# A change to a kernel

A Trainium2 kernel in raw Bass. Each change is traced through the code before it is run; then its result is given, and at the end why.

## The inputs

From the reference program:

~~~python
kernel_name = 'mk_adaln_attn_ffn_d2_seqx_r8_00ec2e'
~~~

The reference program's inputs, by name, type and shape:

~~~text
x: float32 [4, 256, 256]
fside_BxSxS_0: float32 [4, 256, 256]
cond_512: float32 [4, 64]
L0_cond_w: float32 [256]
L0_cond_u: float32 [256]
L0_attn_Wq: float32 [256, 256]
L0_attn_bq: float32 [256]
L0_attn_Wk: float32 [256, 256]
L0_attn_bk: float32 [256]
L0_attn_Wv: float32 [256, 256]
L0_attn_bv: float32 [256]
L0_attn_Wo: float32 [256, 256]
L0_attn_bo: float32 [256]
L0_cond2_w: float32 [256]
L0_cond2_u: float32 [256]
L0_ffn_W1: float32 [1024, 256]
L0_ffn_b1: float32 [1024]
L0_ffn_W2: float32 [256, 1024]
L0_ffn_b2: float32 [256]
L1_cond_w: float32 [256]
L1_cond_u: float32 [256]
L1_attn_Wq: float32 [256, 256]
L1_attn_Wk: float32 [256, 256]
L1_attn_Wv: float32 [256, 256]
L1_attn_Wb: float32 [256, 16]
L1_attn_bb: float32 [16]
L1_attn_Wo: float32 [256, 256]
L1_cond2_w: float32 [256]
L1_cond2_u: float32 [256]
L1_ffn_wg: float32 [256, 8]
L1_ffn_fc1_w: float32 [8, 256, 1024]
L1_ffn_fc1_b: float32 [8, 1024]
L1_ffn_fc2_w: float32 [8, 1024, 256]
L1_ffn_fc2_b: float32 [8, 256]
~~~

## The kernel

This version passes the check below. Parts that the changes do not touch are left out, as marked.

~~~python
from contextlib import ExitStack
import numpy as np
import concourse.bass as bass
from concourse import mybir
F32 = mybir.dt.float32
F32R = mybir.dt.float32r
BF16 = mybir.dt.bfloat16
I32 = mybir.dt.int32
ALU = mybir.AluOpType
ACT = mybir.ActivationFunctionType
AX = mybir.AxisListType
P = 128
B, T, D = 4, 256, 256
N = B * T
CT = D // P
H = 16
HD = D // H
HALF = HD // 2
QT = T // P
VW = HD + 1
NW = 2
NV = 3
GH = 4
NG = H // GH
GHS = (4, 2)
NGS = tuple(H // g for g in GHS)
HID = 1024
MT = HID // P
E = 8
CAP = 2 * N // E
TD = 64
NT = N // P
BLK = 32
NB = P // BLK
NS = T // BLK
HQ = 4
Q4 = H // HQ
QP = Q4 // 2
KG = 5
KP = 4
NK = 3
VB = Q4 * HD + Q4
RUNS_Q = ((0, 1), (0, 2), (1, 3), (0, 1))
RUNS_K = ((0, 2), (0, 2), (0, 1), (2, 3))
SROWS = sum(hi - lo for lo, hi in RUNS_Q) * HD
MROWS = SROWS + 2
MASKED = -1e30
NO_KEY = 1e20
TWO_BF16_ONES = float(np.array([0x3F803F80], np.uint32).view(np.float32)[0])
EXP30 = float(np.exp(np.float32(30.0)))
ROUND = 12582912.0
QMAX = 7.0
THRESHOLD = 0.05
SCORE_SCALE = 1.0 / HD ** 0.5
PRODUCTS = ((0, 0), (0, 1), (1, 0))
RINGS = {
# ... lines 57 to 71 left out
BANKS = {"big": ((0, 1, 2), (3, 4, 5)), "mid": ((0, 1), (2, 3)), "small": ((6,), (7,))}
def ring_of(step):
    if (step[0], None) in RINGS:
        return RINGS[step[0], None]
    return RINGS.get((step[0], step[1] if len(step) > 1 else None))
def group_blocks(g):
    return {0: (7,), 1: (0, 6), 2: (1, 5), 3: (2, 4), 4: (3,)}[g]
def later_blocks(g):
    return {0: (0,), 1: (1, 6), 2: (2, 5), 3: (3, 4)}[g]
def spread(chain, ahead):
    o = []
    for i, unit in enumerate(chain):
        o += [unit] + ahead[i * len(ahead) // len(chain):(i + 1) * len(ahead) // len(chain)]
    return o
def make_order():
    def groups(kind, layer, b):
        n = {"kscores": KG, "kprobs": KP}.get(kind, NGS[layer])
        return [(kind, layer, b, j) for j in range(n)]
# ... lines 90 to 114 left out
    def keys_then_queries(b):
        return [("proj", 1, b, 1), ("split", 1, b, 1), ("proj", 1, b, 0), ("split", 1, b, 0)]
    o += [("requant", 0), ("gate", 2, 0)] + keys_then_queries(0) + [("qload", 0), ("vproj", 0), ("requant", 1), ("gate", 2, 1)]
    o += keys_then_queries(1) + [("qload", 1), ("vproj", 1), ("requant", 2), ("requant", 3), ("gate", 2, 2)]
    o += groups("kscores", 1, 0) + [("kmax", 1, 0)] + groups("scores", 1, 0)[:4] + [("kdiag", 0), ("den", 0), ("blocks", 0)]
    o += groups("kprobs", 1, 0) + groups("scores", 1, 0)[4:] + [("minus", 1, 0), ("max", 1, 0)]
    o += groups("kscores", 1, 1) + [("kmax", 1, 1)] + keys_then_queries(2)
    o += groups("probs", 1, 0) + [("qload", 2), ("kdiag", 1)] + groups("kprobs", 1, 1) + [("vproj", 2)]
    def one_each(steps):
        return [[step] for step in steps]
    def queries(b):
        return one_each(groups("scores", 1, b)) + [[("minus", 1, b), ("max", 1, b)]]
    def out(b):
        return [[("oT", 1, b)], [("wo", 1, b), ("gate", 3, b)]]
    p1, p2, p3 = (one_each(groups("probs", 1, b)) for b in range(1, B))
    ahead = [queries(1) + one_each(groups("kscores", 1, 2)) + [[("kmax", 1, 2)], [("gate", 2, 3)], [("proj", 1, 3, 1), ("split", 1, 3, 1)],
                                                             [("proj", 1, 3, 0), ("split", 1, 3, 0)], [("vproj", 3)], [("kdiag", 2)]],
             [[("otr", 1, 0)]] + p1[:3] + [[("oT", 1, 0)]] + p1[3:6] + out(0)[1:] + p1[6:] + [[("qload", 3)]]
             + one_each(groups("kscores", 1, 3)) + [[("kmax", 1, 3)]] + queries(2)[:4] + [[("kdiag", 3)]] + queries(2)[4:],
             [[("otr", 1, 1)]] + p2[:3] + [[("oT", 1, 1)]] + p2[3:6] + out(1)[1:] + p2[6:] + queries(3),
             [[("otr", 1, 2)]] + p3[:3] + [[("oT", 1, 2)]] + p3[3:6] + out(2)[1:] + p3[6:]]
    for b in range(B):
        solve = [[("inverse", b)] + ([("den", b + 1), ("blocks", b + 1)] if b + 1 < B else []) + [("solve", b, 0, 0), ("solve", b, 0, 1)]]
        for s in range(1, NS):
            solve += [[(kind, b, s - (kind == "update"), half) for half in range(2)] for kind in ("update", "solve")]
        o += sum(spread(solve, ahead[b]), [])
        if b + 2 < B:
            o += groups("kprobs", 1, b + 2)[:3]
        o += [("pv", 1, b)]
        if b + 2 < B:
            o += groups("kprobs", 1, b + 2)[3:]
    o += [("otr", 1, B - 1)] + sum(out(B - 1), [])
    o += [("route",)] + [("ytok", i) for i in range(B)] + [("choice", 0), ("rank", 0), ("choice", 1), ("rank", 1)]
    o += [("xtok", i) for i in range(B)]
    o += [("wsplit", 0, 0), ("wsplit", 0, 1), ("wsplit", 1, 0), ("wsplit", 1, 1), ("dispT", 0), ("up", 0, 0), ("dispT", 1), ("hsplit", 0, 0), ("up", 0, 1)]
    for e in range(E - 2):
        o += [("hsplit", e, 1), ("wsplit", e + 2, 0), ("up", e + 1, 0), ("dispT", e + 2), ("hsplit", e + 1, 0), ("down", e),
              ("wsplit", e + 2, 1), ("up", e + 1, 1)]
    o += [("hsplit", E - 2, 1), ("up", E - 1, 0), ("hsplit", E - 1, 0), ("down", E - 2), ("up", E - 1, 1), ("hsplit", E - 1, 1),
          ("down", E - 1)]
    o += [("early", t) for t in range(NT)] + [("late", t) for t in range(NT)]
    return o
ORDER = make_order()
def lag(order):
    o, held, solving = [], [], False
    for step in order:
        chain = step[0] in ("inverse", "update", "solve", "den", "blocks")
        if step[0] == "inverse":
            solving = True
        if solving and not chain:
            if step[0:2] == ("gate", 2):
                o.append(step)
                continue
            if step[0] == "minus" or step[0] == "kscores" and step[3] == KG - 1:
                o += held + [step]
                held = []
                continue
            if ring_of(step) and any(ring_of(h) for h in held):
                o += held
                held = []
            held.append(step)
            continue
        o.append(step)
        if step[0] == "solve" and step[2] == NS - 1 or not solving:
            solving = solving and step[-1] == 0
        if step[0] in ("update", "solve") and step[-1] == 1 or not solving:
            o += held
            held = []
    return o + held
DVE_ORDER = lag(ORDER)
# ... lines 185 to 189 left out
    for step in ORDER:
# ... lines 191 to 196 left out
        before = {}
# ... lines 198 to 200 left out
        after = {}
# ... lines 202 to 208 left out
USE = count_rings()
NUMBER = {}
for _step in ORDER:
    NUMBER[_step] = sum(1 for s in NUMBER if s[0] == _step[0])
CONSTS = {"ident": P, "tri": P, "ones": P, "cos": T, "sin": CT * T, "masks": 4 * P, "rev": E,
          "trash": 2 * NT}
CONST_W = sum(CONSTS.values())
CONST_AT = {}
# ... lines 217 to 220 left out
COLS = {"w": 4 * CT, "u": 4 * CT, "bq": CT, "bk": CT, "bo": CT, "b1": MT, "b2": CT, "fb1": E * MT}
COL_W = sum(COLS.values())
COL_AT = {}
# ... lines 224 to 227 left out
PARTS_W = 2 * 2 * (CT * HID + MT * D + MT * CAP + CT * CAP)
def program(nc, d):
    with ExitStack() as ctx:
        def sem(name):
            return ctx.enter_context(nc.semaphore(name))
        words = (nc.sbuf_usable_end - nc.sbuf_base) // 4 - 16
        with nc.sbuf_tensor("arena", [P, words], F32) as arena:
            pass
        ctx.enter_context(nc.sbuf_tensor("below_parts", [P, words - PARTS_W], F32))
        psum = ctx.enter_context(nc.psum_tensor("psum", [P, 8, 512], F32))
        top = [0]
        def take(n, at=None):
            if at is None:
                at, top[0] = top[0], top[0] + n
                assert top[0] <= words, (top[0], words)
            return arena[:, at:at + n]
        def v3(ap, a):
            return ap.rearrange("p (a b) -> p a b", a=a)
# ... lines 246 to 252 left out
        QK, KQ, QK_STRICT, KQ_STRICT = range(4)
# ... lines 254 to 260 left out
        G = [v3(take(CT * N), CT) for _ in range(2)]
        wq, wk, wo = (v3(take(CT * D), CT) for _ in range(3))
        wvb_flat = take(CT * HQ * VB)
        wv = v3(wvb_flat[:, 0:CT * D], CT)
        wvb = wvb_flat.rearrange("p (c q n) -> p c q n", c=CT, q=HQ)
        wgate = v3(wvb_flat[:, 0:CT * E], CT)
        th = v3(take(CT * T), CT)
# ... lines 268 to 280 left out
        uaug = uflat[:, 0:QT * H * VW].rearrange("p (t h e) -> p t h e", t=QT, h=H)
        vz = [f[:, 0:NS * Q4 * HD].rearrange("p (s q e) -> p s q e", s=NS, q=Q4) for f in vflat]
        prob = take(H * (T + P)).rearrange("p (h t) -> p h t", h=H)
        otok = v3(take(QT * D), QT)
# ... lines 285 to 293 left out
        w1 = v3(take(CT * HID), CT)
        w2 = v3(take(MT * D), MT)
        e_end = top[0]
        top[0] = r2
        later = [[take(Q4 * (T - (s + 1) * BLK)).rearrange("p (q i) -> p q i", q=Q4) for s in range(NS - 1)]
                 for _ in range(2)]
        ublk = take(NS * Q4 * BLK).rearrange("p (s q e) -> p s q e", s=NS, q=Q4)
        diag = take(BLK * BLK)
        blkA = take(BLK * BLK)
        blkX = take(BLK * BLK)
        blkT = take(BLK * BLK // 4)
        invT = [take(BLK * BLK) for _ in range(2)]
        cT = take(BLK)
        beta = [take(NS * Q4) for _ in range(2)]
        ncc = [take(NS * Q4) for _ in range(B)]
        nbias = take(NS * Q4)
        stack["k", 2] = take(H * T // 2).bitcast(BF16).rearrange("p (h t) -> p h t", h=H)
        vz.append(take(NS * Q4 * HD).rearrange("p (s q e) -> p s q e", s=NS, q=Q4))
        zz = c_["masks"][:, 0:Q4 * HD].rearrange("p (q e) -> p q e", q=Q4)
        accn = c_["masks"][:, P:P + Q4 * BLK].rearrange("p (q e) -> p q e", q=Q4)
        top[0] = max(top[0], e_end)
        def oraw(layer, b):
            return v3(oraw0 if layer == 0 else invT[b % 2], 4)
        top_all = top[0]
        top[0] = r1
        fcw = [(v3(take(CT * HID), CT), v3(take(MT * D), MT)) for _ in range(NW)]
        b2b = v3(G[0].rearrange("p a b -> p (a b)"), E)
        ytok_flat = take(NT * D)
        ytok = v3(ytok_flat, NT)
        xtok = v3(take(NT * D), NT)
        dtok = [v3(ytok_flat[:, i * 2 * D:(i + 1) * 2 * D], 2) for i in range(2)]
        eo = [v3(ytok_flat[:, i * 2 * D:(i + 1) * 2 * D], 2) for i in range(2, 4)]
        got = [v3(fcw[0][i].rearrange("p a b -> p (a b)"), NT) for i in range(2)]
        outt = v3(fcw[1][0].rearrange("p a b -> p (a b)"), NT)
        rt = take(24 * NT * E)
        idx = take(4 * NT).bitcast(I32)
        assert top[0] <= words - PARTS_W, (top[0], words, PARTS_W, r1)
        top[0] = max(top[0], top_all)
        def parts_of(name, rows, n):
            return [[ctx.enter_context(nc.sbuf_tensor(f"{name}_{which}_parts{i}", [P, rows, n], F32R))
                     for which in ("first", "second")] for i in range(2)]
        w_parts = [parts_of("fc1", CT, HID), parts_of("fc2", MT, D)]
        h_parts = parts_of("hidden", MT, CAP)
# ... lines 337 to 341 left out
        def tern_tmp(i):
            return v3(tern_flat, (CT, MT)[i])
        def x_count(g, b):
            return (g - 1) * B + b + 1
        def stack_of(name, layer, b):
            return b % (NK if layer and name == "k" else 2)
        def stack_count(name, layer, b):
            loads = [(l, i) for l in range(layer + 1) for i in range(B) if (l, i) <= (layer, b) and (l or name != "kq")
                     and stack_of(name, l, i) == stack_of(name, layer, b)]
            return 16 * len(RUNS_Q) * len(loads)
        def row_count(name, layer, b):
            n = b // 2 + 1
            if layer and name == "q":
                n += B // 2
            return 16 * n * (1 if name == "q" else HQ)
        R = {}
        rt_at = [0]
        def ra(n):
            rt_at[0] += n
            return rt[:, rt_at[0] - n:rt_at[0]]
        for k in ("logit", "exp", "score", "score2", "t1"):
            R[k] = ra(NT * E)
        for k in ("oh", "pre"):
            R[k] = [ra(NT * E) for _ in range(2)]
        for k in ("mx", "sum", "rec"):
            R[k] = ra(NT)
        for k in ("m", "key", "gate", "pos", "valid", "slot", "tmp", "base"):
            R[k] = [ra(NT) for _ in range(2)]
        idx_s = [idx[:, s * NT:(s + 1) * NT] for s in range(2)]
        idx_g = [idx[:, (2 + s) * NT:(3 + s) * NT] for s in range(2)]
        def big(slot, bank):
            return psum[:, 3 * slot + bank, :]
        def wide(slot):
            return psum[:, 3 * slot:3 * slot + 2, :]
        def pair(slot):
            return psum[:, 2 * slot:2 * slot + 2, :]
        def two(layer, slot):
            return pair(slot) if layer else wide(slot)
        def one(layer, slot):
            return two(layer, slot)[:, 0, :]
        def heads_of(layer, slot):
            if layer:
                return (pair(slot)[:, 0, :].rearrange("p (h t) -> p h t", h=GHS[1]),
                        pair(slot)[:, 1, 0:GHS[1] * P].rearrange("p (h t) -> p h t", h=GHS[1]))
            return (wide(slot).rearrange("p a (h t) -> p (a h) t", h=2),
                    big(slot, 2).rearrange("p (h t) -> p h t", h=GH))
        def block_cols(slot, most, n):
            at = 0 if n == most else 2 * most
            return pair(slot)[:, :, at:at + 2 * n].rearrange("p a (q n) -> p a q n", q=QP)
        def score_cols(slot, g, s):
            return block_cols(slot, T - g * BLK, (s + 1) * BLK)
        def later_cols(slot, g, s):
            return block_cols(slot, T - (g + 1) * BLK, T - (s + 1) * BLK)
        def acc(half):
            return psum[:, 4 + half, :].rearrange("p (q i) -> p q i", q=QP)
        def single(slot):
            return psum[:, 6 + slot, :]
        loaded = {k: sem(f"loaded_{k}") for k in
                  ("columns", "const", "cond", "fs", "fs_rest", "x", "att0", "tern", "beta", "wv1", "att1")}
        written = {r: sem(f"{r}_psum_written") for r in BANKS}
        freed = {(r, s, e): sem(f"{r}_slot{s}_freed_by_{e}")
# ... lines 403 to 413 left out
        nbias_ready = sem("minus_max_ready")
        gate_ready = sem("gate_ready")
        tanh_ready = sem("tanh_ready")
        gated = sem("gated")
        x_ready = sem("x_ready")
        parts_ready = [sem(f"{n}_parts_ready") for n in ("q", "k")]
        stacked = {(o, p): sem(f"stacked_{o}{p}") for o in ("q", "k", "kq") for p in range(NK if o == "k" else 2)}
        parts_stored = [sem(f"{n}_parts_stored") for n in ("q", "k")]
        mparts_ready = {k: sem(f"{k}_parts_ready") for k in ("max", "kmax")}
        mrows = {(o, p): sem(f"max_rows_{o}{p}") for o in ("q", "kq") for p in range(2)}
        tern_in = sem("ternary_abs")
        tern_max = sem("ternary_max")
        tern_sum = sem("ternary_sums")
        tern_abs = sem("ternary_absolute")
        tern_cnt = sem("ternary_counts")
        w_first = sem("expert_weight_first_parts")
        w_second = [sem(f"expert_fc{i + 1}_second_parts") for i in range(2)]
        h_whole = sem("expert_hidden_activated")
        tern_ready = sem("ternary_ready")
        amax_in, amax_out = sem("quant_max_in"), sem("quant_max_out")
        blocks_ready = sem("blocks_ready")
        inv_ready = sem("inverses_ready")
        invT_ready = sem("inverses_T_ready")
        z_ready = sem("rhs_ready")
        acc_written = sem("updates_written")
        pad_ready = sem("zero_columns_ready")
        u_moved = sem("solution_moved")
        zeroed = sem("zero_rows_ready")
        disp_zero = sem("dispatch_zeroed")
        logits_exp_in, logits_exp = sem("logits_in"), sem("logits_exp")
        choice_ready = sem("choice_ready")
        rt_ready = sem("indices_ready")
        scattered = sem("scattered")
        gather_ready = sem("gather_indices_ready")
        w_loaded = [sem(f"expert_weights_{i}") for i in range(NW)]
        b2_loaded = sem("expert_bias_loaded")
        dtok_loaded = [sem(f"dispatched_{i}") for i in range(2)]
        eo_stored = [sem(f"expert_out_stored_{i}") for i in range(2)]
        gathered = [[sem(f"gathered_{k}_{t}") for t in range(NT)] for k in ("early", "late")]
        out_ready = sem("out_ready")
        stored = sem("out_stored")
        block = ctx.enter_context(nc.Block())
        HALVES = [slice(i * H // 2, (i + 1) * H // 2) for i in range(2)]
        def bt(b):
            return slice(b * T, (b + 1) * T)
        def wait_done(eng, step, by):
            ring, slot, n, before, after = USE[step]
            eng.wait_ge(freed[ring, slot, by], after[by])
        def wait_pe(eng, step):
            eng.wait_ge(written[USE[step][0]], USE[step][2] + 1)
        Z_PER_B = 2 * (NS - 1)
        def z_count(b, s, half):
            return Z_PER_B * b + 2 * (s - 1) + half + 1
        def upd_count(b, s, half):
            return Z_PER_B * b + 2 * s + half + 1
        @block.sync
        def _(sp):
            sp.dma_start(cond, d["cond"].rearrange("(o b) t -> o b t", o=1).to_broadcast([P, B, TD])).then_inc(loaded["cond"], 16)
            sp.dma_start(cols, d["columns"]).then_inc(loaded["columns"], 16)
            sp.dma_start(fsT[:, :, bt(0)], d["fsT"][:, :, bt(0)]).then_inc(loaded["fs"], 16)
            sp.dma_start(fsT[:, :, T:N], d["fsT"][:, :, T:N]).then_inc(loaded["fs_rest"], 16)
            sp.dma_start(const, d["consts"]).then_inc(loaded["const"], 16)
            sp.dma_start(xT, d["xT"]).then_inc(loaded["x"], 16)
            for w_, n_ in ((wq, "wq0"), (wk, "wk0"), (wv, "wv0"), (wo, "wo0")):
                sp.dma_start(w_, d[n_]).then_inc(loaded["att0"], 16)
            sp.dma_start(bvb, d["bv"].rearrange("(o c) -> o c", o=1).to_broadcast([P, D])).then_inc(loaded["att0"], 16)
            for hh in range(HQ):
                sp.dma_start(bbb[hh * BLK:(hh + 1) * BLK, :], d["bb"].rearrange("(h q) -> h q", h=HQ)[hh:hh + 1, :].to_broadcast(
                    [BLK, Q4])).then_inc(loaded["beta"], 16)
            sp.dma_start(w1, d["w1T"]).then_inc(loaded["tern"], 16)
            sp.dma_start(w2, d["w2T"]).then_inc(loaded["tern"], 16)
            sp.wait_ge(zeroed, 1)
            sp.dma_start(d["disp"][0:E * CAP, :].rearrange("(p a) c -> p a c", p=P),
                         zero.unsqueeze(1).to_broadcast([P, E * CAP // P, D])).then_inc(disp_zero, 16)
            def load_expert(e):
                for i in range(2):
                    if e >= NW:
                        sp.wait_ge(w_second[i], e - NW + 1)
                    sp.dma_start(fcw[e % NW][i], d[("fc1", "fc2")[i]][e]).then_inc(w_loaded[e % NW], 16)
            def load_dispatched(e):
                if e >= 2:
                    wait_pe(sp, ("dispT", e - 2))
                sp.dma_start(dtok[e % 2], d["disp"][e * CAP:(e + 1) * CAP, :].rearrange("(s p) c -> p s c", p=P)
                             ).then_inc(dtok_loaded[e % 2], 16)
            def load_stack(name, layer, b, i, runs):
                at = stack_of(name, layer, b)
                rows = d["parts"][layer * B + b, i].rearrange("a c (e h) t -> (a c e) h t", h=H)
                r = 0
                for lo, hi in runs:
                    sp.dma_start(stack[name, at][r:r + (hi - lo) * HD, :, :], rows[lo * HD:hi * HD, :, :]
                                 ).then_inc(stacked[name, at], 16)
                    r += (hi - lo) * HD
            for step in ORDER:
# ... lines 507 to 537 left out
                elif kind in ("max", "kmax"):
# ... lines 539 to 545 left out
                    else:
                        for hh in range(HQ):
                            sp.dma_start(stack[name, b % 2][SROWS:MROWS, hh * Q4:(hh + 1) * Q4, :],
                                         src[0:2 * NS * Q4, hh * BLK:(hh + 1) * BLK]).then_inc(mrows[name, b % 2], 16)
                elif kind == "wo" and step[1] == 0 and step[2] == B - 1:
                    wait_pe(sp, step)
                    sp.dma_start(wvb[:, :, :, 0:Q4 * HD], d["wv1"].rearrange("p c (h n) -> p c h n", h=HQ)).then_inc(loaded["wv1"], 16)
                    sp.dma_start(wvb[:, :, :, Q4 * HD:VB], d["wb"].rearrange("p c (h n) -> p c h n", h=HQ)).then_inc(loaded["wv1"], 16)
                elif kind == "solve" and step[3] == 1:
                    _, b, s, _ = step
                    t, r = divmod(s, NB)
                    for half in range(2):
                        wait_done(sp, ("solve", b, s, half), "dve")
                    if b and s == 0:
                        wait_pe(sp, ("pv", 1, b - 1))
                    for hh in range(HQ):
                        sp.dma_start(uaug[r * BLK:(r + 1) * BLK, t, hh * Q4:(hh + 1) * Q4, 0:HD], ublk[hh * BLK:(hh + 1) * BLK, s, :, 0:HD]
                                     ).then_inc(u_moved, 16)
                elif kind == "route":
                    sp.wait_ge(gated, NUMBER["gate", 3, B - 1] + 1)
                    for e in range(NW):
                        load_expert(e)
                    sp.dma_start(b2b, d["fb2"].rearrange("(o e) c -> o e c", o=1).to_broadcast([P, E, D])).then_inc(b2_loaded, 16)
                elif kind == "up" and step[1] == 0:
                    load_expert(NW + step[2])
# ... lines 571 to 590 left out
        def _(pe):
            def acquire(step):
                ring, slot, n, before, after = USE[step]
                for key in before:
                    pe.wait_ge(freed[key], before[key])
                return slot
            def mm(out, lhsT, rhs, start=True, stop=True):
                return nc.tensor.matmul(out, lhsT, rhs, start=start, stop=stop)
            def wrote(step, ins):
                ins.then_inc(written[USE[step][0]], 1)
            count = {}
            for step in ORDER:
# ... lines 603 to 738 left out
                elif kind == "pv":
# ... lines 740 to 744 left out
                    else:
                        pe.wait_ge(u_moved, 16 * HQ * NS * (b + 1))
                        val = uflat
                    slot = acquire(step)
# ... lines 749 to 803 left out
                elif kind == "update":
                    _, b, s, half = step
                    wait_done(pe, ("solve", b, s, half), "dve")
                    if s == 0:
                        wait_done(pe, ("kprobs", 1, b, KP - 1), "act")
                        if b == 0:
                            pe.wait_ge(pad_ready, 1)
                    for qq in range(QP):
                        q = half * QP + qq
# ... lines 813 to 818 left out
                elif kind == "solve":
                    _, b, s, half = step
                    if s == 0:
                        pe.wait_ge(invT_ready, b + 1)
                        wait_done(pe, ("vproj", b), "act")
                    else:
# ... lines 825 to 901 left out
        def _(act):
            own = [0]
            def step_(ins):
                own[0] += 1
                ins.then_inc(act_own, 1)
            def settle():
                act.wait_ge(act_own, own[0])
            def filled(step):
                wait_pe(act, step)
                return USE[step][1]
            def give_back(step, ins):
                ins.then_inc(freed[USE[step][0], USE[step][1], "act"], 1)
            A = nc.scalar.activation
            act.wait_ge(exps_ready, 1)
            A(tf[:, B:2 * B], tf[:, 0:B], ACT.Exp, scale=-1.0).then_inc(ek_ready, 1)
            act.wait_ge(loaded["columns"], 16)
            A(small[:, 0:4 * CT], col["w"], ACT.Exp).then_inc(ek_ready, 1)
            for step in ORDER:
# ... lines 920 to 1005 left out
                elif kind == "kdiag":
                    b = step[1]
                    slot = filled(step)
                    if b:
                        act.wait_ge(blocks_ready, b)
                    else:
                        act.wait_ge(gate_ready, NUMBER["weigh", 3, B - 1] + 1)
                    give_back(step, A(diag, pair(slot).rearrange("p a n -> p (a n)"), ACT.Exp))
                elif kind == "kprobs":
                    _, layer, b, g = step
                    slot = filled(step)
                    if g == 0 and b >= 2:
                        act.wait_ge(acc_written, upd_count(b - 2, NS - 2, 1))
                    for s in later_blocks(g):
                        ins = A(later[b % 2][s].rearrange("p (a q) i -> p a q i", a=2), later_cols(slot, g, s), ACT.Exp)
# ... lines 1021 to 1035 left out
                elif kind == "pv":
# ... lines 1037 to 1044 left out
                    else:
                        wait_pe(act, ("solve", b, NS - 1, 1))
                        act.wait_ge(invT_ready, b + 1)
                    give_back(step, A(oraw(layer, b), two(layer, slot).rearrange("p a (g t) -> p (a g) t", g=2), ACT.Copy))
                elif kind == "oT":
# ... lines 1050 to 1100 left out
        def _(dve):
            V = nc.vector
            own = [0]
            def st(ins):
                own[0] += 1
                ins.then_inc(dve_own, 1)
            def settle():
                dve.wait_ge(dve_own, own[0])
            def link(ins):
                st(ins)
                settle()
            def filled(step):
                wait_pe(dve, step)
                return USE[step][1]
            def give_back(step, ins):
                ins.then_inc(freed[USE[step][0], USE[step][1], "dve"], 1)
            def after_give_back(step):
                wait_done(dve, step, "dve")
            def r3(name, s=None):
                return v3(R[name] if s is None else R[name][s], NT)
            def e8(ap):
                return ap.unsqueeze(2).to_broadcast([P, NT, E])
# ... lines 1123 to 1138 left out
            for step in DVE_ORDER:
# ... lines 1140 to 1230 left out
                elif kind == "kscores":
# ... lines 1232 to 1249 left out
                    if g == KG - 1:
                        dve.wait_ge(nbias_ready, NUMBER[step] + 1)
                        V.nop().then_inc(mparts_ready["kmax"], 1)
                elif kind == "scores":
                    _, layer, b, j = step
# ... lines 1255 to 1285 left out
                elif kind == "wo":
# ... lines 1287 to 1301 left out
                    after_give_back(step)
                    V.nop().then_inc(x_ready, 1)
                elif kind == "largest":
                    i = step[1]
# ... lines 1306 to 1309 left out
                elif kind == "ternary":
# ... lines 1311 to 1319 left out
                    link(V.tensor_scalar(tmp, w_, s_[:, 36:37], None, ALU.is_gt))
                    link(V.scalar_tensor_tensor(out=tmp, in0=w_, scalar=s_[:, 37:38], in1=tmp, op0=ALU.is_lt,
                                                op1=ALU.subtract))
                    link(V.scalar_tensor_tensor(out=w_, in0=w_, scalar=1.0, in1=tmp, op0=ALU.mult, op1=ALU.mult,
                                                accum_out=s_[:, 42 + 2 * i:43 + 2 * i]))
                    V.tensor_copy(w_, tmp).then_inc(tern_cnt, 1)
                elif kind == "alpha":
                    i = step[1]
# ... lines 1328 to 1334 left out
                elif kind == "fc2":
                    _, h, c = step
                    n = NUMBER[step]
                    wait_done(dve, step, "act")
                    st(V.tensor_reduce(small[:, 60 + n:61 + n], ffn[:, c, h * 512:(h + 1) * 512], axis=AX.X,
                                       op=ALU.max, apply_absolute_value=True))
                elif kind == "quant":
                    settle()
                    V.tensor_reduce(small[:, 64:65], small[:, 60:64], axis=AX.X, op=ALU.max).then_inc(amax_in, 1)
                    dve.wait_ge(amax_out, 1)
# ... lines 1345 to 1354 left out
                elif kind == "vproj":
                    b = step[1]
                    slot = filled(step)
                    if b == 0:
                        dve.wait_ge(loaded["beta"], 16 * HQ)
                    wait_done(dve, step, "act")
                    src = pair(slot)[:, :, 0:NB * VB].rearrange("p a (s n) -> p a s n", s=NB)[:, :, :, Q4 * HD:VB]
                    dst = beta[b % 2].rearrange("p (a s q) -> p a s q", a=2, q=Q4)
                    for a in range(2):
                        ins = V.tensor_tensor(dst[:, a], src[:, a], bbb.unsqueeze(1).to_broadcast([P, NB, Q4]), ALU.add)
                        if a:
                            give_back(step, ins)
                        else:
                            st(ins)
                    settle()
                    after_give_back(step)
                elif kind == "den":
                    b = step[1]
                    wait_done(dve, ("kscores", 1, b, KG - 1), "act")
                    link(V.tensor_scalar_max(ncc[b], ncc[b], 1e-20))
                    link(V.reciprocal(ncc[b], ncc[b]))
                    link(V.scalar_tensor_tensor(out=ncc[b], in0=ncc[b], scalar=-1.0, in1=beta[b % 2], op0=ALU.mult,
                                                op1=ALU.mult))
                elif kind == "blocks":
                    b = step[1]
                    if b:
                        dve.wait_ge(inv_ready, b)
                    wait_done(dve, ("kdiag", b), "act")
                    st(V.transpose(cT, ncc[b]))
                    st(V.transpose(blkA.rearrange("p (i j) -> p i j", i=BLK), diag.rearrange("p (n i) -> p i n", i=BLK)))
                    settle()
                    V.nop().then_inc(blocks_ready, 1)
                elif kind == "inverse":
                    b = step[1]
                    dve.wait_ge(inv_ready, b + 1)
                    if b >= 2:
                        wait_pe(dve, ("otr", 1, b - 2))
                    V.transpose(invT[b % 2].rearrange("p (n i) -> p i n", i=BLK),
                                blkX.rearrange("p (i j) -> p i j", i=BLK)).then_inc(invT_ready, 1)
                    dve.wait_ge(invT_ready, b + 1)
                elif kind == "update":
                    _, b, s, half = step
                    qs = slice(half * QP, (half + 1) * QP)
                    dve.wait_ge(acc_written, upd_count(b, s, half))
                    link(V.transpose(accn[:, qs], acc(half)[:, :, (s + 1) * BLK:(s + 2) * BLK]))
                    for q in range(half * QP, (half + 1) * QP):
                        n = (s + 1) * Q4 + q
                        ins = V.scalar_tensor_tensor(out=zz[:, q], in0=accn[:, q, 0:HD], scalar=ncc[b][:, n:n + 1],
                                                     in1=vz[b][:, s + 1, q], op0=ALU.mult, op1=ALU.add)
                        if q % QP:
                            ins.then_inc(z_ready, 1)
                        else:
                            st(ins)
                elif kind == "solve":
                    _, b, s, half = step
                    slot = filled(step)
                    if b and s == 0:
                        dve.wait_ge(u_moved, 16 * HQ * NS * b)
                    give_back(step, V.tensor_copy(ublk[:, s, half * QP:(half + 1) * QP, 0:HD],
                                                  single(slot)[:, 0:QP * HD].rearrange("p (q e) -> p q e", q=QP)))
                elif kind == "route":
                    slot = filled(step)
                    lg = v3(single(slot)[:, 0:NT * E], NT)
                    link(V.reduce_max(R["mx"], lg, AX.X))
                    give_back(step, V.tensor_tensor(r3("logit"), lg, e8(R["mx"]), ALU.subtract))
                    after_give_back(step)
                    V.nop().then_inc(logits_exp_in, 1)
                    dve.wait_ge(logits_exp, 1)
                    link(V.reduce_sum(R["sum"], r3("exp"), AX.X))
                    link(V.reciprocal(R["rec"], R["sum"]))
                    link(V.tensor_tensor(r3("score"), r3("exp"), e8(R["rec"]), ALU.mult))
                elif kind == "choice":
                    s = step[1]
                    revb = c_["rev"].unsqueeze(1).to_broadcast([P, NT, E])
                    cur = r3("score" if s == 0 else "score2")
                    oh, pre = r3("oh", s), r3("pre", s)
                    if s == 0:
                        link(V.memset(pre[:, 0], 0.0))
                    else:
# ... lines 1434 to 1440 left out
                    for t in range(1, NT):
                        link(V.tensor_tensor(pre[:, t], pre[:, t - 1], oh[:, t - 1], ALU.add))
                    V.nop().then_inc(choice_ready, 1)
                    if s == 0:
                        st(V.tensor_tensor(r3("pre", 1)[:, 0], pre[:, NT - 1], oh[:, NT - 1], ALU.add))
                elif kind == "rank":
                    s = step[1]
                    slot = filled(step)
                    pos, key, tmp = R["pos"][s], R["key"][s], R["tmp"][s]
                    tr = c_["trash"][:, s * NT:(s + 1) * NT]
                    give_back(step, V.tensor_tensor(R["t1"], single(slot)[:, 0:NT * E], R["oh"][s], ALU.mult))
                    after_give_back(step)
                    st(V.tensor_scalar(R["base"][s], key, -float(CAP), float(E * CAP - 1), ALU.mult, ALU.add))
                    link(V.reduce_sum(pos, r3("t1"), AX.X))
                    st(V.tensor_scalar(R["valid"][s], pos, float(CAP), None, ALU.is_le))
                    link(V.tensor_tensor(R["slot"][s], R["base"][s], pos, ALU.add))
                    link(V.tensor_tensor(tmp, R["slot"][s], tr, ALU.subtract))
                    link(V.tensor_tensor(tmp, tmp, R["valid"][s], ALU.mult))
                    link(V.tensor_tensor(tmp, tmp, tr, ALU.add))
                    V.tensor_copy(idx_s[s], tmp).then_inc(rt_ready, 1)
                    if s == 1:
                        dve.wait_ge(rt_ready, 2)
                        link(V.tensor_tensor(R["tmp"][0], R["m"][0], R["m"][1], ALU.add))
                        link(V.tensor_scalar_max(R["tmp"][0], R["tmp"][0], 1e-9))
                        link(V.reciprocal(R["tmp"][1], R["tmp"][0]))
                        for i in range(2):
                            link(V.tensor_tensor(R["gate"][i], R["m"][i], R["tmp"][1], ALU.mult))
                            st(V.tensor_tensor(R["gate"][i], R["gate"][i], R["valid"][i], ALU.mult))
                            link(V.tensor_tensor(R["slot"][i], R["slot"][i], R["valid"][i], ALU.mult))
                        first, last, swap, gap = R["key"][0], R["key"][1], R["pos"][0], R["pos"][1]
                        st(V.tensor_tensor(first, R["slot"][0], R["slot"][1], ALU.min))
                        st(V.tensor_tensor(last, R["slot"][0], R["slot"][1], ALU.max))
                        st(V.tensor_tensor(swap, R["slot"][0], R["slot"][1], ALU.is_gt))
# ... lines 1474 to 1528 left out
        def _(pool):
            own = [0]
            def link(ins):
                own[0] += 1
                ins.then_inc(pool_own, 1)
                pool.wait_ge(pool_own, own[0])
            RED = bass.bass_isa.ReduceOp
            G_ = nc.gpsimd
            def ones_rows(layer):
                for par in range(NK if layer else 2):
                    two = stack["k", par][SROWS:MROWS, :, :].rearrange("p h t -> p (h t)").bitcast(F32)
                    G_.memset(two, TWO_BF16_ONES).then_inc(ones_ready, 1)
                    pool.wait_ge(ones_ready, 2 * layer + par + 1)
            G_.memset(zero, 0.0).then_inc(zeroed, 1)
            pool.wait_ge(zeroed, 1)
            ones_rows(0)
            for flat in vflat + [uflat]:
                G_.memset(flat, 1.0).then_inc(aug_ready, 1)
            for step in ORDER:
                kind = step[0]
                if kind == "largest":
                    i = step[1]
                    pool.wait_ge(tern_in, i + 1)
                    G_.partition_all_reduce(small[:, 34 + i:35 + i], small[:, 32 + i:33 + i], P, RED.max
                                            ).then_inc(tern_max, 1)
                    pool.wait_ge(tern_max, i + 1)
                elif kind == "ternary":
                    i = step[1]
                    pool.wait_ge(tern_cnt, i + 1)
                    pool.wait_ge(tern_abs, i + 1)
                    G_.partition_all_reduce(small[:, 46 + 4 * i:48 + 4 * i], small[:, 42 + 2 * i:44 + 2 * i], P, RED.add
                                            ).then_inc(tern_sum, 1)
                    pool.wait_ge(tern_sum, i + 1)
                elif kind == "quant":
                    pool.wait_ge(amax_in, 1)
                    G_.partition_all_reduce(small[:, 65:66], small[:, 64:65], P, RED.max).then_inc(amax_out, 1)
                    pool.wait_ge(amax_out, 1)
                elif kind == "qload" and step[1] == 0:
                    wait_done(pool, ("fc2", 1, CT - 1), "act")
                    pool.wait_ge(parts_ready[0], B + 1)
                    ones_rows(1)
                    pool.wait_ge(gate_ready, NUMBER["weigh", 3, B - 1] + 1)
                    G_.memset(ublk, 0.0).then_inc(pad_ready, 1)
                elif kind == "wo" and step[1] == 0 and step[2] == B - 1:
                    wait_pe(pool, step)
                    for w_, n_ in ((wq, "wq1"), (wk, "wk1"), (wo, "wo1")):
                        G_.dma_start(w_, d[n_]).then_inc(loaded["att1"], 16)
                elif kind == "route":
                    wait_pe(pool, ("vproj", B - 1))
                    G_.dma_start(wgate, d["wg"]).then_inc(loaded["att1"], 16)
                elif kind == "blocks":
                    b = step[1]
                    pool.wait_ge(blocks_ready, b + 1)
                    if b:
                        pool.wait_ge(invT_ready, b)
                    A3 = blkA.rearrange("p (i j) -> p i j", i=BLK)
                    X3 = blkX.rearrange("p (i j) -> p i j", i=BLK)
                    link(G_.tensor_tensor(A3, A3, cT.unsqueeze(2).to_broadcast([P, BLK, BLK]), ALU.mult))
                    link(G_.memset(blkX, 0.0))
                    link(G_.affine_select(out=X3, in_=X3, compare_op=ALU.not_equal, fill=1.0, base=0,
                                          pattern=[[1, BLK], [-1, BLK]], channel_multiplier=0))
                    for k in range(BLK - 1):
                        rows, w = BLK - 1 - k, k + 1
                        tmp = blkT[:, 0:rows * w].rearrange("p (i j) -> p i j", i=rows)
                        link(G_.tensor_tensor(tmp, A3[:, k + 1:BLK, k:k + 1].to_broadcast([P, rows, w]),
                                              X3[:, k:k + 1, 0:w].to_broadcast([P, rows, w]), ALU.mult))
                        ins = G_.tensor_tensor(X3[:, k + 1:BLK, 0:w], X3[:, k + 1:BLK, 0:w], tmp, ALU.add)
                        if k < BLK - 2:
                            link(ins)
                        else:
                            ins.then_inc(inv_ready, 1)
                            pool.wait_ge(inv_ready, b + 1)
                elif kind == "wsplit" and step[2] == 1 and step[1] >= 2:
                    _, e, i = step
                    pool.wait_ge(w_second[1], e)
                    pool.wait_ge(w_first, NUMBER[step] + 1)
                    first, second = w_parts[1][e % 2]
                    G_.tensor_tensor(second[:], fcw[e % NW][1], first[:].bitcast(F32), ALU.subtract).then_inc(w_second[1], 1)
                elif kind == "dispT" and step[1] == 0:
                    wait_done(pool, ("ytok", B - 1), "act")
                    pool.wait_ge(disp_zero, 16)
                    for s in range(2):
                        pool.wait_ge(rt_ready, s + 1)
                        for t in range(NT):
                            G_.indirect_dma_start(out=d["disp"], out_offset=bass.IndirectOffsetOnAxis(
                                ap=idx_s[s][:, t:t + 1], axis=0), in_=ytok[:, t, :], in_offset=None
                            ).then_inc(scattered, 16)
                elif kind in ("early", "late"):
                    t = step[1]
                    i = ("early", "late").index(kind)
                    if t == 0:
                        pool.wait_ge(gather_ready, 2)
                        pool.wait_ge(eo_stored[0], 16 * (E // 2))
                        pool.wait_ge(eo_stored[1], 16 * (E // 2 - 1 + i))
                        pool.wait_ge(w_second[0], E)
                        pool.wait_ge(w_second[1], E)
                    G_.indirect_dma_start(out=got[i][:, t, :], out_offset=None,
                                          in_=d["eo"] if i else d["eo"][0:(E - 1) * CAP, :],
                                          in_offset=bass.IndirectOffsetOnAxis(ap=idx_g[i][:, t:t + 1], axis=0)
                                          ).then_inc(gathered[i][t], 16)
def _tables():
# ... lines 1630 to 1641 left out
    out["rev"] = np.tile(E - np.arange(E), (P, 1))
    out["trash"] = E * CAP + np.arange(2 * NT)[None, :] * P + p[:, None]
    return np.concatenate([np.asarray(out[k], np.float32) for k in CONSTS], axis=1)
def _rows(a):
    return np.ascontiguousarray(a.reshape(-1, P, a.shape[-1]).transpose(1, 0, 2))
def _col(a):
    return a.reshape(-1, P).T
def kernel(**inputs):
# ... lines 1650 to 1657 left out
    arrays = {
        "consts": _tables(), "columns": np.ascontiguousarray(np.concatenate(cols, axis=1)), "cond": a["cond_512"],
        "fsT": _rows(a["fside_BxSxS_0"].reshape(N, D).T), "xT": _rows(a["x"].reshape(N, D).T),
        "bv": a["L0_attn_bv"], "bb": a["L1_attn_bb"], "wb": _rows(a["L1_attn_Wb"]), "wg": _rows(a["L1_ffn_wg"]),
# ... lines 1662 to 1670 left out
    for name, arr in arrays.items():
        arrays[name] = np.ascontiguousarray(arr)
        d[name] = nc.dram_tensor(name, arr.shape, mybir.dt.from_np(arr.dtype), kind="ExternalInput").ap()
    d["parts"] = nc.dram_tensor("parts", (2 * B, 2, 3, CT, P, T), BF16, kind="Internal").ap()
    d["disp"] = nc.dram_tensor("dispatched", (E * CAP + 2 * N, D), F32, kind="Internal").ap()
    d["eo"] = nc.dram_tensor("expert_rows", (E * CAP, D), F32, kind="Internal").ap()
    d["out"] = nc.dram_tensor("out", (N, D), F32, kind="ExternalOutput").ap()
# ... lines 1678 to 1681 left out
~~~

## The check

Each version is built for the chip and then run in the instruction-level simulator with its race detector on. The run must end, and the outputs must be finite and agree with the reference within bounds. A version can fail by a data race, a semaphore race, a deadlock, NaN or inf, wrong values, a read of memory that it has not written, or a refusal by the build. The simulator fills memory that was never written with NaN and refuses most reads of bytes that still belong to an earlier tile.

## Change 1, to the kernel above

~~~diff
--- before.py
+++ after.py
@@ -134,10 +134,13 @@
              [[("otr", 1, 1)]] + p2[:3] + [[("oT", 1, 1)]] + p2[3:6] + out(1)[1:] + p2[6:] + queries(3),
              [[("otr", 1, 2)]] + p3[:3] + [[("oT", 1, 2)]] + p3[3:6] + out(2)[1:] + p3[6:]]
     for b in range(B):
+        if b == 0:
+            o += [("column", 0, k) for k in range(BLK - 1)]
         solve = [[("inverse", b)] + ([("den", b + 1), ("blocks", b + 1)] if b + 1 < B else []) + [("solve", b, 0, 0), ("solve", b, 0, 1)]]
         for s in range(1, NS):
             solve += [[(kind, b, s - (kind == "update"), half) for half in range(2)] for kind in ("update", "solve")]
-        o += sum(spread(solve, ahead[b]), [])
+        columns = one_each(("column", b + 1, k) for k in range(BLK - 1)) if b + 1 < B else []
+        o += sum(spread(spread(solve, ahead[b]), columns), [])
         if b + 2 < B:
             o += groups("kprobs", 1, b + 2)[:3]
         o += [("pv", 1, b)]
@@ -312,6 +315,7 @@
         zz = c_["masks"][:, 0:Q4 * HD].rearrange("p (q e) -> p q e", q=Q4)
         accn = c_["masks"][:, P:P + Q4 * BLK].rearrange("p (q e) -> p q e", q=Q4)
         top[0] = max(top[0], e_end)
+        A3, X3 = (f.rearrange("p (i j) -> p i j", i=BLK) for f in (blkA, blkX))
         def oraw(layer, b):
             return v3(oraw0 if layer == 0 else invT[b % 2], 4)
         top_all = top[0]
@@ -432,7 +436,6 @@
         tern_ready = sem("ternary_ready")
         amax_in, amax_out = sem("quant_max_in"), sem("quant_max_out")
         blocks_ready = sem("blocks_ready")
-        inv_ready = sem("inverses_ready")
         invT_ready = sem("inverses_T_ready")
         z_ready = sem("rhs_ready")
         acc_written = sem("updates_written")
@@ -1377,16 +1380,23 @@
                                                 op1=ALU.mult))
                 elif kind == "blocks":
                     b = step[1]
-                    if b:
-                        dve.wait_ge(inv_ready, b)
                     wait_done(dve, ("kdiag", b), "act")
-                    st(V.transpose(cT, ncc[b]))
-                    st(V.transpose(blkA.rearrange("p (i j) -> p i j", i=BLK), diag.rearrange("p (n i) -> p i n", i=BLK)))
-                    settle()
-                    V.nop().then_inc(blocks_ready, 1)
+                    st(V.memset(blkX, 0.0))
+                    link(V.transpose(cT, ncc[b]))
+                    V.transpose(blkA.rearrange("p (i j) -> p i j", i=BLK), diag.rearrange("p (n i) -> p i n", i=BLK)
+                                ).then_inc(blocks_ready, 1)
+                    dve.wait_ge(blocks_ready, b + 1)
+                    st(V.memset(blkX[:, 0:BLK * BLK:BLK + 1], 1.0))
+                    link(V.tensor_tensor(A3, A3, cT.unsqueeze(2).to_broadcast([P, BLK, BLK]), ALU.mult))
+                elif kind == "column":
+                    k = step[2]
+                    rows, w = BLK - 1 - k, k + 1
+                    tmp = blkT[:, 0:rows * w].rearrange("p (i j) -> p i j", i=rows)
+                    link(V.tensor_tensor(tmp, A3[:, k + 1:BLK, k:k + 1].to_broadcast([P, rows, w]),
+                                         X3[:, k:k + 1, 0:w].to_broadcast([P, rows, w]), ALU.mult))
+                    link(V.tensor_tensor(X3[:, k + 1:BLK, 0:w], X3[:, k + 1:BLK, 0:w], tmp, ALU.add))
                 elif kind == "inverse":
                     b = step[1]
-                    dve.wait_ge(inv_ready, b + 1)
                     if b >= 2:
                         wait_pe(dve, ("otr", 1, b - 2))
                     V.transpose(invT[b % 2].rearrange("p (n i) -> p i n", i=BLK),
@@ -1408,8 +1418,8 @@
                 elif kind == "solve":
                     _, b, s, half = step
                     slot = filled(step)
-                    if b and s == 0:
-                        dve.wait_ge(u_moved, 16 * HQ * NS * b)
+                    if s == 0:
+                        dve.wait_ge(*((u_moved, 16 * HQ * NS * b) if b else (pad_ready, 1)))
                     give_back(step, V.tensor_copy(ublk[:, s, half * QP:(half + 1) * QP, 0:HD],
                                                   single(slot)[:, 0:QP * HD].rearrange("p (q e) -> p q e", q=QP)))
                 elif kind == "route":
@@ -1576,28 +1586,6 @@
                 elif kind == "route":
                     wait_pe(pool, ("vproj", B - 1))
                     G_.dma_start(wgate, d["wg"]).then_inc(loaded["att1"], 16)
-                elif kind == "blocks":
-                    b = step[1]
-                    pool.wait_ge(blocks_ready, b + 1)
-                    if b:
-                        pool.wait_ge(invT_ready, b)
-                    A3 = blkA.rearrange("p (i j) -> p i j", i=BLK)
-                    X3 = blkX.rearrange("p (i j) -> p i j", i=BLK)
-                    link(G_.tensor_tensor(A3, A3, cT.unsqueeze(2).to_broadcast([P, BLK, BLK]), ALU.mult))
-                    link(G_.memset(blkX, 0.0))
-                    link(G_.affine_select(out=X3, in_=X3, compare_op=ALU.not_equal, fill=1.0, base=0,
-                                          pattern=[[1, BLK], [-1, BLK]], channel_multiplier=0))
-                    for k in range(BLK - 1):
-                        rows, w = BLK - 1 - k, k + 1
-                        tmp = blkT[:, 0:rows * w].rearrange("p (i j) -> p i j", i=rows)
-                        link(G_.tensor_tensor(tmp, A3[:, k + 1:BLK, k:k + 1].to_broadcast([P, rows, w]),
-                                              X3[:, k:k + 1, 0:w].to_broadcast([P, rows, w]), ALU.mult))
-                        ins = G_.tensor_tensor(X3[:, k + 1:BLK, 0:w], X3[:, k + 1:BLK, 0:w], tmp, ALU.add)
-                        if k < BLK - 2:
-                            link(ins)
-                        else:
-                            ins.then_inc(inv_ready, 1)
-                            pool.wait_ge(inv_ready, b + 1)
                 elif kind == "wsplit" and step[2] == 1 and step[1] >= 2:
                     _, e, i = step
                     pool.wait_ge(w_second[1], e)
~~~

### Trace

1. The diff, hunk by hunk.
- `make_order`: 31 steps `("column", 0, k)` before the first solve chain, and 31 steps `("column", b + 1, k)` spread through chain b for b = 0..2.
- `A3, X3`: views of blkA and blkX, now in the outer scope.
- Semaphore `inv_ready` removed.
- DVE `blocks`: the `inv_ready` wait goes. DVE now zeroes blkX, writes cT and blkA, raises blocks_ready on the second transpose, writes the diagonal of ones and scales A3.
- DVE `column`: one product into blkT, one add into X3.
- DVE `inverse`: the `inv_ready` wait goes.
- DVE `solve`: for b = 0, s = 0, a wait for pad_ready 1.
- Pool `blocks` branch removed, with its waits on blocks_ready, invT_ready and inv_ready.

2. Order in ORDER. Can a column precede its `blocks`? For b = 0 the first unit of `solve` is one list: inverse 0, den 1, blocks 1, solve halves. There are 1 + 2·7 = 15 units. ahead[0] has 9 + 5 + 6 = 20 units, so the inner spread gives 35. The outer spread inserts `columns[i*31//35:(i+1)*31//35]`: i = 0 inserts none, i = 1 inserts column 0, i = 17 inserts 15:15 (none), i = 34 inserts 30:31. All 31 appear once, in order, after blocks 1. For b = 1, ahead[1] has 28 units, giving 43; b = 2 gives 35 again. For b = 3 the list is empty. The columns of batch 0 follow the blocks 0 already placed among the kscores and scores.

3. DVE_ORDER. `lag` does not name "column" in `chain`, so does deferral reorder it? While solving, columns enter `held` in order, behind the immediately appended blocks b+1. While solving, `held` is flushed at each update or solve with half 1, at a last kscores, at minus, or before a ring step when a held step has a ring. After `("solve", b, 7, 1)` solving becomes False and `held` is emptied; later columns are appended directly. Inverse b+1 comes only after that. Order k = 0..30 is kept and all columns precede their inverse.

4. Rings. RINGS and `count_rings` are partly left out. The printed `ring_of` uses `.get`, so a kind with no entry gives None, as a ringless step must. Then `any(ring_of(h) for h in held)` is not altered by columns, and slot order stays. `NUMBER` counts per kind, so no other kind's number moves.

5. DVE `blocks`, first trip b = 0. `wait_done(dve, ("kdiag", 0), "act")` precedes `st(V.memset(blkX, 0.0))`. The region overlays earlier buffers; ACT's kdiag waits for `gate_ready` at weigh 3 of the last batch before writing diag in that region, and DVE inherits the wait. Pool's old blkX write followed the same point through blocks_ready, so the early write keeps its guard.

6. Inside `blocks`, are same-engine hazards closed? The Trainium skill's VectorE page warns that DRAIN does not make a same-engine read after write safe. `link(V.transpose(cT, ncc[b]))` waits for all of own[0], the zero memset included. The blkA transpose is awaited by `dve.wait_ge(blocks_ready, b + 1)`. Only then come the diagonal memset and the A3 product, and the link on the product covers both. The slice 0:1024:33 names 0, 33, ..., 1023: 32 elements, the diagonal.

7. blocks_ready now rises before A3 is scaled. Could kdiag b+1 overwrite something still read? It writes only diag, and diag's sole reader, the transpose, carries the increment. ACT's `act.wait_ge(blocks_ready, b)` therefore covers it. The scaled blkA is private to DVE in the printed lines.

8. Columns. k = 0: rows 31, w 1, tmp 31 elements. k = 15: rows 16, w 16, 256 elements, exactly blkT's 1024/4. k = 30: rows 1, w 31. Both operations are linked: tmp lands before the add, and the add lands before row k+1 of X3 is read or tmp is rewritten. The two factors and the in-place add are those Pool used; the operands are fp32 SBUF tensors starting at partition 0, so the start quadrants agree. The values are the same recurrence.

9. Batch reuse of blkX, blkA, cT. Inverse b reads blkX with an increment of invT_ready and waits `invT_ready, b + 1`; blocks b+1 then zeroes blkX. blkA and cT were last read by linked instructions. For these three buffers the removed `inv_ready` and Pool `invT_ready` waits guarded cross-engine accesses that are now all on DVE.

10. Orders that used to pass through Pool. Pool zeroes ublk at qload 0, raising pad_ready; DVE's first solve writes ublk. Before, inv_ready carried this order. Now the tuple selects `(pad_ready, 1)` for b = 0, s = 0, and half 0 waits before its copy. SP's DMAs from ublk into uaug wait for the solves, so they inherit Pool's memsets of ublk and uflat. PE's update has its own pad_ready wait. For b > 0 the u_moved wait is the old one.

11. Pool running ahead. After qload 0 its next printed work is `route`: `wait_pe(pool, ("vproj", B - 1))` before the wgate DMA into the wvb space, whose readers are the vproj matmuls. Expert and scatter steps keep w_first, rt_ready and eo_stored waits. invT[b%2] keeps its otr wait for b ≥ 2; its first writes follow kdiag 0.

12. Deadlock? Columns hold no cross-engine wait. Pool's route to pad_ready needs fc2, parts_ready B+1 and weigh, all before the first solve on DVE. ACT's kdiag 1 needs blocks_ready 1, raised before inverse 0. No cycle forms.

13. Names. `one_each` accepts a generator, and `A3, X3` come after the takes. Whether an unseen line still uses inv_ready cannot be told; the printed uses are all removed. SBUF space is unchanged.

14. Weighing. The riskiest new access is the first DVE solve write to ublk, whose order with Pool's memset lost its path; `dve.wait_ge(*(... (pad_ready, 1)))` closes it. The column updates are closed by `link`. No fault is met, so a pass is forecast, with residual doubt in the left-out ring code.

Verdict before the run: it passes the check (chance of passing: 91 in 100).

### Result

The version passed the check. It also gave the right result on a Trainium2 chip.

## Why change 1 passed

A near version failed with a data race:

~~~text
RaceCondition: Single-core race (core 0)
WRITE(arena) without proper synchronization with prior op WRITE(arena) which is Pool instruction #24, but this WRITE is only synchronized with Pool instructions through #23.
Prior Instruction I-10333 :  PL Memset wait:S[gate_ready]>=16 out=[dt.float32@arena_set+42968:[[53205, 128], [1, 1024]]] mode=Const constant=0  update:S[zero_columns_ready]++1
Current Instruction I-8849 : DVE TensorCopy wait:S[small_psum_written]>=8 out=[dt.float32@arena_set+42968:[[53205, 128], [32, 2], [1, 16]]] in=[dt.float32@psum_set+3584:[[4096, 128], [1, 32]]]  update:S[small_slot1_freed_by_dve]++1
~~~

From that version to this one:

~~~diff
--- before.py
+++ after.py
@@ -1419,6 +1419,6 @@
                     _, b, s, half = step
                     slot = filled(step)
-                    if b and s == 0:
-                        dve.wait_ge(u_moved, 16 * HQ * NS * b)
+                    if s == 0:
+                        dve.wait_ge(*((u_moved, 16 * HQ * NS * b) if b else (pad_ready, 1)))
                     give_back(step, V.tensor_copy(ublk[:, s, half * QP:(half + 1) * QP, 0:HD],
                                                   single(slot)[:, 0:QP * HD].rearrange("p (q e) -> p q e", q=QP)))
~~~

The change most easily breaks at the first solve of batch 0. Pool still runs `G_.memset(ublk, 0.0).then_inc(pad_ready, 1)`, and DVE writes `ublk` in `solve`.

In the kernel before the change, Pool raised `inv_ready` after that memset in its own program. DVE waited for it in `inverse`, ahead of every solve, and so was ordered behind the zeroing. The change moves the inverse to DVE and removes that path. The `pad_ready` wait in PE's `update` starts only after solve 0 has been released, so it cannot protect it.

The added `dve.wait_ge(*(... (pad_ready, 1)))` restores the order before the half 0 copy.

The near version lacks only this wait. Its message names Memset I-10333, updating `zero_columns_ready` (`pad_ready`), and TensorCopy I-8849. Both outputs start at `arena_set+42968`. The copy's `[[32, 2], [1, 16]]` is QP = 2 heads of HD = 16 columns, from PSUM offset 3584 = 7·512. DVE is ordered only through Pool #23, while the memset is #24.

The rule is the message's: two writes to the same bytes need an order. The skill overview likewise says the engines synchronize only through semaphores. This version passed the check and gave the right result on the chip; the near version on a chip is not run.

The trace in hindsight. The forecast was right. Step 10 decided it: it named `inv_ready` as the lost path and `(pad_ready, 1)` as the new one. Its numbers hold on recount: 15, 20, 35, 28 and 43 units, 31 columns, 32 diagonal elements, 256 elements of `blkT`. Step 4 rested on the left-out `RINGS` and `count_rings`. Step 5's overlay rested on left-out region lines, and step 12 on unprinted producers of `parts_ready` and `gate_ready`. The pass settles in the simulator that the ring slots stay consistent, that no hang forms and that no unseen line still needs `inv_ready`.

To carry over. When work moves from one engine to another and its semaphore is removed, list every earlier access, read or write, that the semaphore also ordered, such as the old engine's memset, and find the wait that now orders each before the next access that conflicts with it.
